# A change to a kernel

A Trainium2 kernel in raw Bass. Each change is traced through the code before it is run; then its result is given, and at the end why.

## The inputs

From the reference program:

~~~python
kernel_name = 'mk_vit_tower_d1_tok_img768_r4_a4e7ed'
~~~

The reference program's inputs, by name, type and shape:

~~~text
x: float32 [16, 3, 64, 64]
L0_tok_W0: float32 [64, 48]
L0_tok_b0: float32 [64]
L0_tok_W1: float32 [64, 192]
L0_tok_b1: float32 [64]
L0_tok_W2: float32 [64, 768]
L0_tok_b2: float32 [64]
L0_tok_Wf: float32 [192, 192]
L0_tok_bf: float32 [192]
L0_tok_idx0: int32 [4096]
L0_tok_idx1: int32 [1024]
L0_tok_idx2: int32 [256]
L0_attn_w_qkv: float32 [192, 576]
L0_attn_w_out: float32 [192, 192]
L0_attn_b_out: float32 [192]
L0_attn_ln_g: float32 [192]
L0_attn_ln_b: float32 [192]
L0_ffn_Wr: float32 [16, 192]
L0_ffn_W1: float32 [16, 192, 768]
L0_ffn_b1: float32 [16, 768]
L0_ffn_W2: float32 [16, 768, 192]
L0_ffn_b2: float32 [16, 192]
~~~

## The kernel

This version passes the check below. Parts that the changes do not touch are left out, as marked.

~~~python
import concourse.bass as bass
from concourse import mybir
from contextlib import ExitStack
def vit_tower(nc, x0, x1, x2, w0t, w1t, w2t, b012, wft, bf, idx0, idx1, idx2, w_qkv, w_out, b_out, ln_g, ln_b,
              wrt, ew1, eb1, ew2, eb2, c_ident, c_tri, c_interp1, c_interp2, c_iota, out):
    fp32, bf16, i32, u32 = mybir.dt.float32, mybir.dt.bfloat16, mybir.dt.int32, mybir.dt.uint32
    ALU, ACT, AX = mybir.AluOpType, mybir.ActivationFunctionType, mybir.AxisListType
    ds = bass.ds
    P = 128
    B, T, E = out.shape
    TT = T // P
    NT = B * TT
# ... lines 13 to 33 left out
    NE, _, FF = ew1.shape
# ... lines 35 to 46 left out
    SEG = P + NT * P
    RW, PR = E + 16, 16
    OFF = 2 * NT * P + P + 2 * P * PR
    EPS = 1e-5
    SCALE = 1.0 / HD ** 0.5
    slot_d = nc.dram_tensor("slot_rows", (NE * SEG + P * PR, RW), fp32).ap()
# ... lines 53 to 63 left out
    with ctx:
# ... lines 65 to 146 left out
        pad_i = early([P, 2, PR], i32)
# ... lines 148 to 151 left out
        N_X2 = B // B2 * (2 * X2 + E) + 2 * TOPK * TT + 2 * PR
# ... lines 153 to 173 left out
        padt2 = under_qs([P, PR, RW])
# ... lines 175 to 178 left out
        on = sb("on", [P, TT, HEADS, HD])
# ... lines 180 to 193 left out
        padt = sb("padt", [P, PR, RW])
# ... lines 195 to 263 left out
        S, ST, M0, M1 = BK[:, 0:HU, :], BK[:, HU:2 * HU, :], BK[:, 6, :], BK[:, 7, :]
# ... lines 265 to 274 left out
        names = ("ld_const ld_fold ld_idx0 ld_idx1 ld_idx2 ga0 ga1 ga2 dve_init pool_init act_xs "
# ... lines 276 to 278 left out
                 "act_yb dve_st2 dve_mv2 dve_yn dve_st3 dve_mv3 dve_x2 dve_lg dve_pick dve_ls dve_cnt dve_pr dve_adr act_ex pe_rk act_xc dve_ln pool_vid st_id0 st_id1 pool_rs1 pool_rs2 pool_rs3 "
# ... lines 280 to 310 left out
        def moe_loads(sp):
# ... lines 312 to 314 left out
            def rows(t):
                at = sp.value_load(rowi[0:1, t:t + 1], min_val=0, max_val=NE * SEG + P * PR - P)
# ... lines 317 to 320 left out
                sp.dma_start(xt[t % NB][:, :], slot_d[ds(at, P), :]).then_inc(s[f"m_x{t % NB}"], 16)
# ... lines 322 to 450 left out
        def early_rows(act, t):
            at = act.value_load(rowi[0:1, t:t + 1], min_val=0, max_val=NE * SEG + P * PR - P)
            act.wait_ge(s["m_xT"], t - NB + 1)
            nc.scalar.dma_start(xt[t % NB][:, :], slot_d[ds(at, P), :]).then_inc(s[f"m_x{t % NB}"], 16)
# ... lines 455 to 537 left out
        def early_entries(dve):
            V = nc.vector
            V.tensor_scalar(seen_g[:, :], seen_i[:, PAD:], float(-P), float(SEG), ALU.mult, ALU.add)
# ... lines 541 to 565 left out
        def table_places(dve):
# ... lines 567 to 580 left out
            V.scalar_tensor_tensor(r_x4[:, 3:4], r_e[:, :], float(SEG), r_t[:, :], ALU.mult, ALU.add)
# ... lines 582 to 651 left out
        def t_fetch(pool, t):
# ... lines 653 to 657 left out
            at = pool.value_load(rowi[0:1, t:t + 1], min_val=0, max_val=NE * SEG + P * PR - P)
            nc.gpsimd.dma_start(xt[t % NB][:, :], slot_d[ds(at, P), :]).then_inc(s[f"m_f{t % NB}"], 16)
# ... lines 660 to 758 left out
        def _(pe):
# ... lines 760 to 1129 left out
            pe.wait_ge(s["dve_init"], 4)
# ... lines 1131 to 1133 left out
        def _(act):
# ... lines 1135 to 1191 left out
            def a_exp(i, u, src=ST):
                if isinstance(i, int) and U * i + TURN.index(u) == 0:
                    act.wait_ge(s["st_id1"], 16)
# ... lines 1195 to 1320 left out
        def _(dve):
            nc.vector.memset(ones[:, :], 1.0).then_inc(s["dve_init"], 1)
# ... lines 1323 to 1326 left out
            nc.vector.memset(tot[:, NE:NE + 1], float(B * SEG))
            nc.vector.memset(ones16[:, :], 1.0).then_inc(s["dve_init"], 1)
            dve.wait_ge(s["dve_init"], 2)
# ... lines 1330 to 1333 left out
            nc.vector.memset(padt[:, :, :], 0.0)
            nc.vector.memset(padt2[:, :, :], 0.0)
            for p in range(2):
                last = nc.vector.memset(xr[p][:, :, :, :], 0.0)
            last.then_inc(s["dve_init"], 1)
            dve.wait_ge(s["dve_init"], 3)
# ... lines 1340 to 1342 left out
            nc.vector.tensor_copy(ident16[:, :], ident[:, :]).then_inc(s["dve_init"], 1)
# ... lines 1344 to 1353 left out
            nc.vector.tensor_copy(padt[:, :, E], pad_i[:, 0, :])
            last = nc.vector.tensor_copy(padt2[:, :, E], pad_i[:, 1, :])
            last.then_inc(s["dve_init"], 1)
            def lanes():
# ... lines 1358 to 1364 left out
                dve.wait_ge(s["dve_init"], 5)
# ... lines 1366 to 1498 left out
            def b_adr(j, p):
# ... lines 1500 to 1508 left out
                nc.vector.scalar_tensor_tensor(adr[p][:, :, :], ix[:, :, 0:TOPK].rearrange("p t k -> p k t"), float(SEG),
# ... lines 1510 to 1607 left out
                b_stats(k)
                b_adr(l, l % 2)
                b_x2(k)
                b_yst(j)
                t_biased(dve, 0)
                b_yn(j)
                ln_own(j)
                t_biased(dve, 1)
                b_stats_own(j)
                t_across(dve, 4)
                b_lg(k)
                b_top(k, raw(k))
                b_x2(j)
                t_biased(dve, 2)
                b_hot(k)
                b_count(k, k % 2)
                t_across(dve, 5)
                b_adr(k, k % 2)
                t_biased(dve, 3)
                t_across(dve, 6)
                b_lg(j)
                b_top(j, raw(j))
                t_biased(dve, 4)
                b_hot(j)
                b_count(j, j % 2)
                t_across(dve, 7)
                t_biased(dve, 5)
                t_across(dve, 8)
                early_taken(dve)
                table_ends(dve)
                b_adr(j, j % 2)
                t_biased(dve, 6)
                t_across(dve, 9)
                table_places(dve)
                t_biased(dve, 7)
                t_across(dve, 10)
                t_biased(dve, 8)
                t_across(dve, 11)
                table_lists(dve)
                t_biased(dve, 9)
                t_across(dve, 12)
                for t in range(10, NEARLY - 2):
                    t_biased(dve, t)
                    t_across(dve, t + 3)
            over_images(dve, step, -4, 2, 4, drain)
            moe_vector(dve)
        @block.gpsimd
        def _(pool):
            nc.gpsimd.memset(mhalf[:, :], -0.5)
            nc.gpsimd.memset(epsc[:, :], EPS).then_inc(s["pool_init"], 1)
            nc.gpsimd.iota(pid_i[:, :], [[1, 1]], base=0, channel_multiplier=1).then_inc(s["pool_init"], 1)
            for p in range(2):
                for k in range(TOPK):
                    last = nc.gpsimd.iota(vid_i[:, p, k, :], [[1, TT]], base=k * FIRST + TT * (p - 2),
                                          channel_multiplier=NT)
            last.then_inc(s["pool_init"], 1)
            for p in range(2):
                last = nc.gpsimd.iota(pad_i[:, p, :], [[1, PR]], base=FIRST + NTOK + p * P * PR, channel_multiplier=PR)
            last.then_inc(s["pool_init"], 1)
            nc.gpsimd.iota(place_i[:, :], [[1, NEARLY // 3], [NEARLY // 3, 3]], base=0, channel_multiplier=0) \
                .then_inc(s["pool_init"], 1)
            nc.gpsimd.memset(cum[:, :, :, :], 1.0).then_inc(s["pool_init"], 1)
            pool.wait_ge(s["ld_idx2"], 16)
            for c in range(T2 * GP // P):
                nc.gpsimd.indirect_dma_start(g2[:, c, :], None, x2,
                                             bass.IndirectOffsetOnAxis(i2[:, c:c + 1], 0)).then_inc(s["ga2"], 16)
            pool.wait_ge(s["ld_idx1"], 16)
            for c in range(T1 * GP // P):
                nc.gpsimd.indirect_dma_start(g1r[:, c, :], None, x1,
                                             bass.IndirectOffsetOnAxis(i1[:, c:c + 1], 0)).then_inc(s["ga1"], 16)
            pool.wait_ge(s["ld_idx0"], 16)
            for c in range(TT):
                for g in range(GP):
                    at = c * GP + g
                    if at == 9:
                        pool.wait_ge(s["act_wf"], 2)
                        pool.wait_ge(s["dve_wf"], 1)
                    if at == 12:
                        pool.wait_ge(s["act_x2T_"], 1)
                    if at == 17:
# ... lines 1688 to 1693 stand in the diff
                        pool.wait_ge(s["ld_o2"], 32)
# ... lines 1695 to 1706 stand in the diff
                nc.gpsimd.tensor_tensor(var[:, :], mv[:, :, 1], epsc[:, :], ALU.add).then_inc(added, 1)
                pool.wait_ge(added, n + 1)
                nc.gpsimd.tensor_tensor(rs[:, :], var[:, :], mhalf[:, :], ALU.pow).then_inc(done, 1)
            def f_qk3(n, which, ready, done):
                pool.wait_ge(ready, n + 1)
                c = STAGE[which]
                nc.gpsimd.tensor_tensor(qk[:, 2, c, :], qkr[:, c, :], qk[:, 1, c, :], ALU.subtract).then_inc(done, 1)
            def a_nm(i, v):
                pool.wait_ge(s["dve_max"], U * i + 2 * v + 2)
                wait_prev(pool, s["pe_nmT"], 2 * i)
                m, rest, at = negmax[:, :, v * HH:(v + 1) * HH], nmr[:, v, :, :], NPART * (2 * i + v)
                one = ones[:, 0:TT * HH].rearrange("p (t h) -> p t h", t=TT)
                nc.gpsimd.tensor_tensor(nm[:, v, :, 0, :], m, one, ALU.mult).then_inc(s["pool_nmp"], 1)
                pool.wait_ge(s["pool_nmp"], at + 1)
                nc.gpsimd.tensor_tensor(rest, m, nm[:, v, :, 0, :], ALU.subtract).then_inc(s["pool_nmp"], 1)
                pool.wait_ge(s["pool_nmp"], at + 2)
                nc.gpsimd.tensor_tensor(nm[:, v, :, 1, :], rest, one, ALU.mult).then_inc(s["pool_nmp"], 1)
                pool.wait_ge(s["pool_nmp"], at + 3)
                nc.gpsimd.tensor_tensor(nm[:, v, :, 2, :], rest, nm[:, v, :, 1, :], ALU.subtract) \
                    .then_inc(s["pool_nm"], 1)
            def ln(j):
                hj = hr[:, ds(TT * j, TT), :]
                pool.wait_ge(s["dve_yn"], j + 1)
                nc.gpsimd.tensor_tensor(yg[:, :, :], yn[:, :, :], lng_b[:, :].unsqueeze(1).to_broadcast([P, TT, E]),
                                        ALU.mult).then_inc(s["pool_ln"], 1)
                pool.wait_ge(s["pool_ln"], 2 * j + 1)
                nc.gpsimd.tensor_tensor(yl[:, :, :], yg[:, :, :], lnb_b[:, :].unsqueeze(1).to_broadcast([P, TT, E]),
                                        ALU.add).then_inc(s["pool_ln"], 1)
                pool.wait_ge(s["pool_ln"], 2 * j + 2)
                nc.gpsimd.tensor_tensor(hj, hj, yl[:, :, :], ALU.add).then_inc(s["pool_h2"], 1)
                apart(pool)
                pool.wait_ge(s["pool_h2"], j + 1)
            def res(j):
                hj = hr[:, ds(TT * j, TT), :]
                apart(pool)
                pool.wait_ge(s["dve_x2"], j + 1)
                nc.gpsimd.tensor_tensor(hj, hj, x2c[:, :, :], ALU.add).then_inc(s["pool_r"], 1)
            def b_vid(j, p):
                pool.wait_ge(s[f"st_id{p}"], 16 * TOPK * TT * half(j, p) + 16)
                pool.wait_ge(s["dve_adr"], 2 * j + 2)
                pool.wait_ge(s["act_xc"], j + 1)
                nc.gpsimd.tensor_tensor(xr[p][:, :, :, E], xr[p][:, :, :, E], step4[:, :, :], ALU.add).then_inc(s["pool_vid"], 1)
            def b_place(j, p, k, t):
                apart(pool)
                pool.wait_ge(s["pool_vid"], j + 1)
                nc.gpsimd.indirect_dma_start(slot_d, bass.IndirectOffsetOnAxis(adr[p][:, k, t:t + 1], 0),
                                             xr[p][:, t, k, :], None).then_inc(s[f"st_id{p}"], 16)
            def step(i, p, on):
                if on(1):
                    f_qk3(i + 1, 0, s["act_q2"], s["pool_q3"])
                if on(-3):
                    rsqrt(rs3, mv3, var3, s["dve_mv3"], s["dve_x2"], s["pool_var3"], s["pool_rs3"], i - 3)
                if on(1):
                    f_qk3(i + 1, 1, s["act_k2"], s["pool_k3"])
                if on(-4):
                    b_vid(i - 4, p)
                    b_place(i - 4, p, 0, 0)
                if on(0):
                    a_nm(i, 0)
                if on(-4):
                    b_place(i - 4, p, 0, 1)
                if on(-3):
                    res(i - 3)
                if on(2):
                    rsqrt(rs1, mv1, var1, s["dve_mv1"], s["dve_x1"], s["pool_var1"], s["pool_rs1"], i + 2)
                if on(-2):
                    rsqrt(rs2, mv2, var2, s["dve_mv2"], s["dve_yn"], s["pool_var2"], s["pool_rs2"], i - 2)
                if on(0):
                    a_nm(i, 1)
                if on(-4):
                    b_place(i - 4, p, 1, 0)
                if on(-2):
                    ln(i - 2)
                if on(-4):
                    b_place(i - 4, p, 1, 1)
            def rs2_(j):
                rsqrt(rs2, mv2, var2, s["dve_mv2"], s["dve_yn"], s["pool_var2"], s["pool_rs2"], j)
            def rs3_(j):
                rsqrt(rs3, mv3, var3, s["dve_mv3"], s["dve_x2"], s["pool_var3"], s["pool_rs3"], j)
            def place(j, *at):
# ... lines 1787 to 1856 left out
    T, P = 256, 128
# ... lines 1858 to 1886 left out
~~~

## The check

Each version is built for the chip and then run in the instruction-level simulator with its race detector on. The run must end, and the outputs must be finite and agree with the reference within bounds. A version can fail by a data race, a semaphore race, a deadlock, NaN or inf, wrong values, a read of memory that it has not written, or a refusal by the build. The simulator fills memory that was never written with NaN and refuses most reads of bytes that still belong to an earlier tile.

## Change 1, to the kernel above

~~~diff
--- before.py
+++ after.py
@@ -1688,6 +1688,12 @@
                         pool.wait_ge(s["dve_g1"], 1)
                     if at == 20:
                         pool.wait_ge(s["act_x1T_"], 1)
+                        pool.wait_ge(s["dve_init"], 5)
+                        nc.gpsimd.dma_start(slot_d[0:NE * SEG, :].rearrange("(e s) c -> e s c", e=NE)[:, 0:P, :]
+                                            .rearrange("e (b r) c -> e b (r c)", r=PR),
+                                            padt[:, :, :].rearrange("p r c -> p (r c)")).then_inc(s["st_id0"], 16)
+                        nc.gpsimd.dma_start(slot_d[NE * SEG:NE * SEG + P * PR, :].rearrange("(p r) c -> p (r c)", r=PR),
+                                            padt2[:, :, :].rearrange("p r c -> p (r c)")).then_inc(s["st_id1"], 16)
                     if at == 24:
                         pool.wait_ge(s["dve_o2"], 1)
                     if at == 29:
@@ -1695,12 +1701,6 @@
                     nc.gpsimd.indirect_dma_start(g0[:, c, g, :], None, x0,
                                                  bass.IndirectOffsetOnAxis(i0[:, c, g:g + 1], 0)) \
                         .then_inc(s["ga0"], 16)
-            pool.wait_ge(s["dve_init"], 5)
-            nc.gpsimd.dma_start(slot_d[0:NE * SEG, :].rearrange("(e s) c -> e s c", e=NE)[:, 0:P, :]
-                                .rearrange("e (b r) c -> e b (r c)", r=PR),
-                                padt[:, :, :].rearrange("p r c -> p (r c)")).then_inc(s["st_id0"], 16)
-            nc.gpsimd.dma_start(slot_d[NE * SEG:NE * SEG + P * PR, :].rearrange("(p r) c -> p (r c)", r=PR),
-                                padt2[:, :, :].rearrange("p r c -> p (r c)")).then_inc(s["st_id1"], 16)
             def rsqrt(rs, mv, var, ready, free, added, done, n):
                 pool.wait_ge(ready, n + 1)
                 wait_prev(pool, free, n)
~~~

### Trace

1. The diff, hunk by hunk.
- Hunk 1, inside `if at == 20:` on the Pool queue: adds `pool.wait_ge(s["dve_init"], 5)`, a DMA from `padt` to the first P rows of each segment of `slot_d` (`st_id0` +16), and a DMA from `padt2` to the last P*PR rows (`st_id1` +16).
- Hunk 2, after the x0 gather loop: removes the same wait and the same two DMAs. Shapes, operands and increments are unchanged. The block moves ahead of the gathers from at=20 onward.

2. Does the block run exactly once? The index is `at = c * GP + g`, with c from 0 to TT-1 and g from 0 to GP-1. T is 256 and P is 128, so TT=2. Each value of at arises once, and at=20 exists if 2*GP is above 20. GP's definition is left out. Milestones at 24 and 29 stand in the same loop, and the x1 loop of `T1 * GP // P` gathers gives no contrary bound. At at=0, 9, 12 and 17 nothing new happens. At at=20 the order is `act_x1T_`, then `dve_init`, then pad 0, pad 1 and gather 20. At the last trip only a gather follows. So each DMA is issued once, as before, provided the milestone is reached.

3. Can Pool now wait for ever? The five increments of `dve_init`, all on the Vector engine, are: `ones` (1), `ones16` (2), the last `xr` memset (3), `ident16` (4), and the `padt2` copy of `pad_i[:, 1, :]` (5). The printed waits between them are `dve_init` 2 and 3, which the engine's own earlier instructions meet. The copies need `pad_i`, made by Pool's iota. That iota precedes `pool.wait_ge(s["ld_idx2"], 16)` and every gather, so Pool's part is issued long before at=20.

4. A cycle would need the Vector queue to wait, ahead of the fifth increment, for gather 20 or later (a high `ga0` count) or for something behind it. Lines 1323-1326, 1330-1333, 1340-1342 and 1344-1353 are left out; no printed line in that stretch waits on `ga0`, `st_id0` or `st_id1`. The `lanes` function is defined after the fifth increment and itself waits `dve_init` 5, which places the printed lane work behind it. Where `dve_wf` and `dve_g1` are raised is left out. No cycle is shown; this remains the one open dependency.

5. Are the source bytes complete at the earlier read? `padt` is memset, then `dve.wait_ge(s["dve_init"], 3)`, then column E is copied; `padt2` follows likewise. The last copy carries the fifth increment. Vector instructions are a strict FIFO by the Trainium skill's Tensor engine page, and engine-attached updates fire on completion. The `padt` copy precedes the `padt2` copy. The value 5 is the total of the printed increments, so it covers both copies. The removed wait was the same value and travels with its DMAs; no other wait between at=20 and the loop's end was needed for these bytes.

6. Could something overwrite a source while the DMA reads it? `padt` has its own `sb` allocation. `padt2` is `under_qs`, so it shares storage. The printed guard is in `a_exp`: for the first unit, `act.wait_ge(s["st_id1"], 16)`. Issuing the read earlier does not weaken this, because 16 still means that this DMA has finished. Gathers 20 and later write `g0`. If that lay over `padt2`, those gathers would also have spoiled the old, later read, so the order shift exposes no fresh overlap there.

7. DRAM order. The two destinations are disjoint: rows below NE*SEG, and rows from there on. Row scatters to `slot_d` come from `b_place`, behind `b_vid`, which waits `16 * TOPK * TT * half(j, p) + 16` on `st_id{p}`. For j=0, p=0, if `half` is 0, that is 16: exactly the pad. For p=1 the wait is 16 on `st_id1`, and Pool has already passed the p=0 wait in its own order. The scatters are therefore still after the fills.

8. Semaphore mixing. Between the old and new places only `ga0` is raised by Pool's gathers, so `st_id0` and `st_id1` receive no extra contributor and the first 16 on each is still the pad's. Counts on `ga0` are unchanged.

9. Neighbours and legality. Both DMAs are plain fp32 copies on the Pool queue, already legal in form, with no PSUM operand. They sit between gathers 19 and 20 without sharing bytes. The Trainium skill's DMA page says that issue order is not completion order; no consumer relies on it here, since the waits are on completion counts. No allocation grows.

10. Weighing. The riskiest new access is the earlier read of `padt2`; `pool.wait_ge(s["dve_init"], 5)` closes its start and the `st_id1` wait in `a_exp` its end. The residual risk is a hang through an unprinted Vector wait before the fifth increment; the printed lines show none. The forecast is a pass.

Verdict before the run: it passes the check (chance of passing: 89 in 100).

### Result

The version passed the check. It also gave the right result on a Trainium2 chip.

## Why change 1 passed

A near version failed with a data race:

~~~text
RaceCondition: Single-core race (core 0)
WRITE(slot_rows) without proper synchronization with prior op WRITE(slot_rows) that updates st_id0 to 16, but this WRITE only waited on st_id0 >= 0. Both are SDMA packets (numbered per (queue, engine) ring, over the whole run, in the order their producers registered them): prior is packets on SWDGE queue 0 (qPoolDynamic) engines 0,1,2,3,4,5,6,7,8,9,10,11,12,13,14,15 (#10 on engine 0); current is packets on SWDGE queue 0 (qPoolDynamic) engines 0,1,2,3,4,5,6,7,8,9,10,11,12,13,14,15 (#13 on engine 0): same ring (engine 0), but no packet from #10 up to (not including) #13 carries DMB or WB, and a  [cut]
[cut]
~~~

From that version to this one:

~~~diff
--- before.py
+++ after.py
@@ -1689,10 +1689,10 @@
                     if at == 20:
                         pool.wait_ge(s["act_x1T_"], 1)
-                    pool.wait_ge(s["dve_init"], 5)
-                    nc.gpsimd.dma_start(slot_d[0:NE * SEG, :].rearrange("(e s) c -> e s c", e=NE)[:, 0:P, :]
-                                        .rearrange("e (b r) c -> e b (r c)", r=PR),
-                                        padt[:, :, :].rearrange("p r c -> p (r c)")).then_inc(s["st_id0"], 16)
-                    nc.gpsimd.dma_start(slot_d[NE * SEG:NE * SEG + P * PR, :].rearrange("(p r) c -> p (r c)", r=PR),
-                                        padt2[:, :, :].rearrange("p r c -> p (r c)")).then_inc(s["st_id1"], 16)
+                        pool.wait_ge(s["dve_init"], 5)
+                        nc.gpsimd.dma_start(slot_d[0:NE * SEG, :].rearrange("(e s) c -> e s c", e=NE)[:, 0:P, :]
+                                            .rearrange("e (b r) c -> e b (r c)", r=PR),
+                                            padt[:, :, :].rearrange("p r c -> p (r c)")).then_inc(s["st_id0"], 16)
+                        nc.gpsimd.dma_start(slot_d[NE * SEG:NE * SEG + P * PR, :].rearrange("(p r) c -> p (r c)", r=PR),
+                                            padt2[:, :, :].rearrange("p r c -> p (r c)")).then_inc(s["st_id1"], 16)
                     if at == 24:
                         pool.wait_ge(s["dve_o2"], 1)
~~~

The easiest place to break was the number of times the pad block runs. The DMA from `padt` fills the same rows of `slot_d` each time, with no wait on `st_id0` between two fills. In this version the block is indented under `if at == 20:`. Since `at = c * GP + g` takes each value once, each DMA is issued once.

The near version had the same lines at the level of the `if`, in the body of the `g` loop, so they ran on every trip. Its message reports a WRITE of `slot_rows` racing with an earlier WRITE that takes `st_id0` to 16, while the later one "only waited on st_id0 >= 0". The pair is not named by line; likely it is the `padt` DMA of the first trip and that of the second. The deciding rule is on the DMA skill page, and the message agrees: two DMAs on one queue that write the same rows are not ordered by the queue; a wait on the full completion count orders them.

One issue also keeps the count right. `b_vid` waits for `16 * TOPK * TT * half(j, p) + 16`, whose final 16 is a single pad; extra fills would have met it early (not run separately). The sources are guarded by `pool.wait_ge(s["dve_init"], 5)`, the fifth increment, on the last `padt2` copy.

The trace in hindsight. Step 2 decided it: one trip with `at` equal to 20, so one issue of each DMA. The recount gives five printed `dve_init` increments.

Step 5 takes strict FIFO, with the fifth increment on the later `padt2` copy, as enough for the `padt` copy. Step 7's "The scatters are therefore still after the fills" goes further than its wait: at p=0 that covers `st_id0` only, and `b_adr` and the `act_xc` producer are largely unprinted. Steps 2, 4, 6 and 7 rest on left-out `GP`, Vector waits, `under_qs` and `half`. The pass settles step 4's doubt: no hang occurred, in the simulator or on the chip.

To carry over. When one-time DMA writes are moved into a loop body, check by indentation and index how often they are issued, because repeated writes of the same DRAM rows with no drain between them need a completion wait between them and add to every count on their semaphore.
